# A change to a kernel

A Trainium2 kernel in raw Bass. Each change is traced through the code before it is run; then its result is given, and at the end why.

## The inputs

The reference program's inputs, by name, type and shape:

~~~text
L0_attn_x: float32 [8, 256, 128]
L0_attn_in_w: float32 [256, 128]
L0_attn_in_b: float32 [256]
L0_attn_conv_w: float32 [256, 1, 4]
L0_attn_conv_b: float32 [256]
L0_attn_xp_w: float32 [32, 256]
L0_attn_xp_b: float32 [32]
L0_attn_out_w: float32 [128, 16]
L0_attn_out_b: float32 [128]
L0_ffn_w1_w: float32 [512, 128]
L0_ffn_w1_s: float32 [512]
L0_ffn_w2_w: float32 [512, 128]
L0_ffn_w2_s: float32 [512]
L0_ffn_h1_w: float32 [512, 512]
L0_ffn_h1_s: float32 [512]
L0_ffn_h2_w: float32 [512, 512]
L0_ffn_h2_s: float32 [512]
L0_ffn_w3_w: float32 [128, 512]
L0_ffn_w3_s: float32 [128]
L1_attn_wq: float32 [128, 1024]
L1_attn_wk: float32 [128, 1024]
L1_attn_wv: float32 [128, 1024]
L1_attn_wo: float32 [1024, 128]
L1_attn_W1: float32 [16, 64, 64]
L1_attn_b1: float32 [16, 1, 64]
L1_attn_theta: float32 [16, 64, 1]
L1_attn_theta_bias: float32 [16, 1, 1]
L1_attn_alpha: float32 [64]
L1_attn_gamma: float32 [16, 1, 64]
L1_attn_beta: float32 [16, 1, 64]
L1_ffn_gate_w: float32 [8, 128]
L1_ffn_gate_b: float32 [8]
L1_ffn_w1: float32 [8, 128, 512]
L1_ffn_b1: float32 [8, 512]
L1_ffn_w2: float32 [8, 512, 128]
L1_ffn_b2: float32 [8, 128]
L1_ffn_sw1: float32 [128, 512]
L1_ffn_sb1: float32 [512]
L1_ffn_sw2: float32 [512, 128]
L1_ffn_sb2: float32 [128]
~~~

## The kernel

This version passes the check below. Parts that the changes do not touch are left out, as marked.

~~~python
# ... lines 1 to 3 stand in the diff
F32 = mybir.dt.float32
F32R = mybir.dt.float32r
U32 = mybir.dt.uint32
ALU = mybir.AluOpType
ACT = mybir.ActivationFunctionType
AX_X = mybir.AxisListType.X
P = 128
BATCH, SEQ, D = 8, 256, 128
TOK = BATCH * SEQ
NB = 512
NBLK = TOK // NB
# ... lines 15 to 17 left out
DI, NST, TAPS = 256, 16, 4
DC = DI // P
PAD = TAPS - 1
NH, HD, CH = 16, 64, 64
NCH = SEQ // CH
NQ = NH // 2
QD = NQ * HD
EXP = 8
NE = EXP + 1
# ... lines 27 to 39 stand in the diff
M_CENTER, M_MEAN, M_NEG, M_IDENT = range(4)
class Signal:
    def __init__(self, sem, per):
        self.sem, self.per = sem, per
# ... lines 44 to 47 left out
def build(nc, a, out):
    with ExitStack() as ctx:
        def sb(name, shape, dt=F32):
            return ctx.enter_context(nc.sbuf_tensor(name, shape, dt))
        def sem(name):
            return ctx.enter_context(nc.semaphore(name))
# ... lines 54 to 62 left out
        def mat(n):
            return mats[:, n * P:(n + 1) * P]
        def col(name, k=0, n=1, rows=P):
            return cols[0:rows, COLS[name][0] + k:COLS[name][0] + k + n]
# ... lines 67 to 71 left out
        wq = sb("wq", [P, 2, NH * HD], F32R)
        wk = sb("wk", [P, 2, NH * HD], F32R)
        wt = sb("wt", [P, 2, NH * HD], F32R)
        sw1 = sb("sw1", [P, HID])
        xb_s = sb("xb_s", [P, 2, NB], F32R)
# ... lines 77 to 89 stand in the diff
        w_th, gate_w = gw[:, 0:NH], gw[:, NH:NH + EXP]
        wqo = sb("wqo", [P, D])
        w_init = sb("w_init", [P, QD])
        e_init = sb("e_init", [P, NH * HD])
        gg = sb("gg", [P, NH * HD])
        gb = got[:, 0].rearrange("p k d -> p (k d)")
        xb_t = sb("xb_t", [P, 2, NB], F32R)
# ... lines 97 to 129 left out
        xp_w = xg[:, 1].rearrange("p t d -> p (t d)")[:, 0:DC * 96].rearrange("p (k n) -> p k n", k=DC)
        xp_b = small[0:96, 378:379]
        out_w = xgT[0:NST, 1, P:P + D]
        pstat = small[:, 0:16]
        dev = small[:, 64:80]
        be_wo = small[:, 381:382]
        eps_ln = small[:, 379:381]
# ... lines 137 to 143 stand in the diff
        idf = scratch[:, 896:928].rearrange("p (j e) -> p j e", e=2)
        tsum = scratch[:, 928:944].rearrange("p (j e) -> p j e", e=1)
# ... lines 146 to 148 left out
        table = acc[:, 0:QUADS * 4 * KC * EXP]
        all_ones, lower = acc[:, 0:P], acc[:, P:2 * P]
        ahead, full = acc[:, 1280:1408], acc[:, 1408:1536]
        rows, steps, ends, tiles, bases = (acc[:, 1536 + n:1536 + n + w] for n, w in (
            (0, 4 * QUADS), (64, NT), (80, EXP), (88, EXP), (96, EXP)))
# ... lines 154 to 160 stand in the diff
        WBUF = 5
        def shared(i):
            return got[:, i // 2].rearrange("p k d -> p (k d)")[:, i % 2 * NB:(i % 2 + 1) * NB]
        def wbuf(k):
            n = k % WBUF
            return wtile[:, n] if n < 3 else got[:, n - 1].rearrange("p (a k) d -> p a (k d)", a=2)
# ... lines 167 to 174 stand in the diff
        PREP = 18
        CLOADS = 15 * 16
# ... lines 177 to 204 left out
        x_st = [sem("x_st" + str(i)) for i in range(NBLK)]
        x_ld = sem("x_ld")
        b_cld = signal("b_cld", 16)
# ... lines 208 to 215 stand in the diff
        z_ve = signal("z_ve", 2 * NCH)
        z_r = signal("z_r", 2 * NCH)
# ... lines 218 to 231 left out
        s_out, s_in, s_add = sem("s_out"), sem("s_in"), sem("s_add")
# ... lines 233 to 268 left out
        slot_no = {k: n for n, (k, _, _) in enumerate(slots)}
        last_slot = {n % 7: (s, v) for n, (_, s, v) in enumerate(slots)}
        def slot_bank(*key):
            return bank(2) if key == ("norm", 1, NBLK - 1) else bank(slot_no[key] % 7)
        RING0 = 4
        ring = []
        def ring_pair(kind, i, c, who):
            ring.extend(((kind, i, (c, p)), who) for p in range(2))
        def ring_each(kind, i, who):
            ring.extend(((kind, i, q), who) for q in range(NQ))
# ... lines 279 to 289 stand in the diff
        def ring_tiles(steps):
            for k in steps:
                if k == 0:
                    ring.append((("qt", 0, 0), r_act))
                if k >= 2:
                    ring.append((("y", k - 2, 0), r_act))
                if (k + 1) % 4 == 0 and k + 1 < TILES:
# ... lines 297 to 348 left out
        taken_no = {}
# ... lines 350 to 371 left out
        def _(sp):
# ... lines 373 to 401 left out
            sp.dma_start(wkT, a["wkT"]).then_inc(ld_c, 16)
            sp.dma_start(sw2[:, :, :], a["mw2"][:, EXP * KC:, :]).then_inc(ld_m, 16)
# ... lines 404 to 410 stand in the diff
            sp.wait_ge(b_ctc, 1)
            sp.dma_start(comb_dram, combT_all).then_inc(c_st, 16)
            sp.wait_ge(c_st, 16)
            def comb_of(i):
                if i:
                    sp.wait_ge(t_out.sem, t_out.at(i - 1, 1))
                sp.dma_start(combT[:, :].rearrange("e (j t) -> e j t", t=P),
                             comb_by_e[:, i * NCH:(i + 1) * NCH, :]).then_inc(b_cld.sem, 16)
# ... lines 419 to 424 stand in the diff
                if k >= WBUF:
                    sp.wait_ge(r_pe, ring_no["y", k - WBUF, 0] + 1)
                e = sp.value_load(tile_e[0:1, k:k + 1], min_val=0, max_val=EXP - 1)
                sp.dma_start(wbuf(k)[:, 0], a["mw1"][:, bass.ds(e, 1), :]).then_inc(w_ld[k % WBUF], 16)
                sp.dma_start(wbuf(k)[:, 1].rearrange("p (k d) -> p k d", d=D),
                             a["mw2"].rearrange("p (e k) d -> p e k d", k=KC)[:, bass.ds(e, 1)])\
                    .then_inc(w_ld[k % WBUF], 16)
# ... lines 432 to 437 left out
            sp.wait_ge(x_sc, 2 * NT * 16)
            slots_in(0)
            for k in range(WBUF):
                weights_in(k)
            slots_in(1)
            for k in range(TILES):
                n = k // 4
                if k + WBUF < TILES:
# ... lines 446 to 458 stand in the diff
                elif i + 1 < NBLK:
                    sp.wait_ge(f_add, i)
                else:
                    sp.wait_ge(t_res.sem, t_res.at(i, 1))
                sp.dma_start(out[:, i * NB:(i + 1) * NB], acc[:, i * NB:(i + 1) * NB]).then_inc(t_dma, 16)
            sp.wait_ge(t_dma, NBLK * 16)
        @block.gpsimd
        def _(pool):
# ... lines 467 to 470 left out
            pool.memset(zeros, 0.0).then_inc(zeroed, 1)
# ... lines 472 to 484 left out
            def step(ins):
                done[0] += 1
                ins.then_inc(p_pool, 1)
# ... lines 488 to 500 left out
            def split_tokens(i):
                pool.tensor_copy(xb_s[:, 0], xn[:, i * NB:(i + 1) * NB]).then_inc(b_xs.sem, 1)
                pool.wait_ge(b_xs.sem, b_xs.at(i, 1))
                pool.tensor_tensor(xb_s[:, 1], xn[:, i * NB:(i + 1) * NB], xb_s[:, 0],
                                   ALU.subtract).then_inc(b_xs.sem, 1)
                pool.tensor_scalar(xb_t[:, 0], xn[:, i * NB:(i + 1) * NB], 1.0, None, ALU.add).then_inc(b_xs.sem, 1)
                pool.wait_ge(b_xs.sem, b_xs.at(i, 3))
                pool.tensor_scalar(x_less[:, :], xb_t[:, 0], 1.0, None, ALU.subtract).then_inc(b_xs.sem, 1)
                pool.wait_ge(b_xs.sem, b_xs.at(i, 4))
                pool.tensor_tensor(xb_t[:, 1], xn[:, i * NB:(i + 1) * NB], x_less[:, :],
                                   ALU.subtract).then_inc(b_xs.sem, 1)
            def query_deviations(i, c):
                for p in range(2):
# ... lines 514 to 546 stand in the diff
            split_tokens(0)
            spreads(1, 2)
            spreads(1, 3)
            for i in range(NBLK):
                for c in range(NCH):
# ... lines 552 to 558 left out
                    pool.tensor_tensor(small[:, 64:80], small[:, 16:32],
                                       eta_all[:, (i * NCH + c) * NH:(i * NCH + c + 1) * NH], ALU.mult).then_inc(z_ce, 1)
# ... lines 561 to 572 left out
        def _(pe):
            def open_slot(*key):
                n = slot_no[key]
                if n >= 7:
                    _, s, v = slots[n - 7]
                    pe.wait_ge(s, v)
                return slot_bank(*key)
            def centre(turn, i):
# ... lines 581 to 589 left out
                pe.matmul(bank(7), mat(M_CENTER), x_sb[:, blk(i)], start=True, stop=True).then_inc(ln_centred, 1)
            def squares_mean(turn, i):
# ... lines 592 to 597 left out
                for j in range(NB // P):
                    mm = pe.matmul(to[:, j:j + 1], lsq[:, j * P:(j + 1) * P], mats[:, M_MEAN * P:M_MEAN * P + 1],
                                   start=True, stop=True)
                mm.then_inc(ln_var, 1)
            def spread_over(turn, i):
                pe.wait_ge(ln_dg, norm_no[turn, i] + 1)
                pe.matmul(slot_bank("norm", turn, i), mat(M_MEAN), lsq, start=True, stop=True).then_inc(ln_bc, 1)
            def gates(to, a, z):
                for j in range(a, z):
                    mm = pe.matmul(to[:, (j - a) * (NH + EXP):(j - a + 1) * (NH + EXP)], xn[:, j * P:(j + 1) * P],
                                   gw[:, :], start=True, stop=True)
                mm.then_inc(b_gate, 1)
            def state_inputs(i):
                pe.wait_ge(a_hs.sem, a_hs.at(i, DC))
                to = open_slot("xp", i, 0)[0:96]
                for k in range(DC):
                    mm = pe.matmul(to, xp_w[:, k], hs[:, k], start=(k == 0), stop=(k == DC - 1))
                mm.then_inc(a_xp.sem, 1)
            def folded_weights():
# ... lines 617 to 622 left out
                for q in range(NQ):
                    mm = pe.matmul(to[:, 2 * P:2 * P + NH].rearrange("p (h q) -> p q h", h=2)[:, q],
                                   wkT[:, q], col("theta", 2 * q, 2), start=True, stop=True)
                mm.then_inc(p_pe, 1)
# ... lines 627 to 636 left out
            for i in range(NBLK):
# ... lines 638 to 652 left out
                for k in range(KC):
                    pe.wait_ge(a_u.sem, a_u.at(i, k + 1))
                    for m in range(KC):
                        mm = pe.matmul(to[m], h1[:, k, m * P:(m + 1) * P], u0[:, k],
# ... lines 657 to 663 left out
                for k in range(KC):
                    pe.wait_ge(a_g1.sem, a_g1.at(i, k + 1))
                    for m in range(KC):
                        mm = pe.matmul(to[m], h2[:, k, m * P:(m + 1) * P], g1[:, k],
                                       start=(k == 0), stop=(k == KC - 1), skip_group_check=True)
                        if k == KC - 1:
                            mm.then_inc(a_h2.sem, 1)
# ... lines 671 to 681 left out
                for k in range(KC):
                    pe.wait_ge(a_g2.sem, a_g2.at(i, k + 1))
                    mm = pe.matmul(to, w3[:, k], g2[:, k], start=(k == 0), stop=(k == KC - 1))
                mm.then_inc(a_w3.sem, 1)
# ... lines 686 to 697 left out
            def free(kind, i, which):
                n = ring_no[kind, i, which]
                if n >= 3:
                    k, who = ring[n - 3]
                    pe.wait_ge(who, taken_no[k])
# ... lines 703 to 705 left out
            def product(to, left, right):
                for n, (l, r) in enumerate(((0, 0), (1, 0), (0, 1))):
                    mm = pe.matmul(to, left(l), right(r), start=(n == 0), stop=(n == 2))
                return mm
# ... lines 710 to 724 left out
            def turn(kind, i, c, pair):
                for s in range(2):
                    to = free(kind, i, (c, s))
                    for n in range(4):
                        mm = pe.transpose(to[:, n * P:(n + 1) * P], pair(4 * s + n), mat(M_IDENT))
                    mm.then_inc(r_pe, 1)
# ... lines 731 to 740 left out
            def shared_down(i):
                if i:
                    pe.wait_ge(s_in, i)
                pe.wait_ge(r_act, taken_no["su", i, KC - 1])
                pe.wait_ge(ld_m, 16)
                pe.matmul(bank(7), wqo[:, :], xn[:, i * NB:(i + 1) * NB], start=True, stop=False, skip_group_check=True)
                for f in range(KC):
                    mm = pe.matmul(bank(7), sw2[:, f], hid[:, f], start=False, stop=(f == KC - 1),
                                   skip_group_check=True)
                mm.then_inc(s_out, 1)
            def slots_turned(n):
# ... lines 752 to 758 stand in the diff
                pe.wait_ge(r_act, taken_no["qt", n, 0])
                pe.wait_ge(w_ld[k % WBUF], 32 * (k // WBUF + 1))
                to = free("mu", k, 0)
                for f in range(KC):
                    mm = pe.matmul(to[:, f * P:(f + 1) * P], wbuf(k)[:, 0, f * P:(f + 1) * P],
                                   xgT[:, n % 2, t * P:(t + 1) * P], start=True, stop=True)
                mm.then_inc(r_pe, 1)
            def tile_down(k):
                pe.wait_ge(r_act, taken_no["mu", k, 0])
                to = free("y", k, 0)
                for f in range(KC):
                    mm = pe.matmul(to[:, 0:P], hidt[:, k % 2, f], wbuf(k)[:, 1, f * P:(f + 1) * P],
                                   start=(f == 0), stop=(f == KC - 1))
                mm.then_inc(r_pe, 1)
# ... lines 773 to 783 left out
            def through(to, x, w, i, c, done, first):
                if not first:
                    pe.wait_ge(r_dve, taken_no["w", i, (c if done is q_pe else c - 1, 1)])
                pe.wait_ge(z_bias, 4 * (biased[0] + biased[2]))
                for p in range(2):
                    for q in range(NQ):
                        for b in range(BPB):
# ... lines 791 to 793 left out
                            mm = pe.matmul(ps[64 * b:64 * b + 64, at:at + HD], x[r, q, fr:fr + CH],
                                           w(r, b, q), start=False, stop=True, skip_group_check=True)
                    mm.then_inc(done.sem, 1)
# ... lines 797 to 811 left out
            def keys_through(i, c):
                if c:
                    through(0, xkT, lambda r, b, q: wst[r, b, q * HD:(q + 1) * HD], i, c, z_pe, False)
                else:
                    pe.wait_ge(r_act, taken_no["k", i, NQ - 1])
# ... lines 817 to 823 left out
            def queries_through(i, c):
                if c == 0:
                    pe.wait_ge(r_act, taken_no["q", i, NQ - 1])
                through(2, xqT, lambda r, b, q: wst[r, b, q * HD:(q + 1) * HD], i, c, q_pe, False)
            def updates(i, c):
                pe.wait_ge(r_act, taken_no["kt", i, (c, 1)])
                to = [free("w", i, (c, b)) for b in range(BPB)]
                pe.wait_ge(z_eg.sem, z_eg.at(i, 2 * c + 2))
                for b in range(BPB):
                    for q in range(NQ):
                        for p in range(2):
# ... lines 835 to 837 left out
                            mm = pe.matmul(to[b][64 * p:64 * p + 64, q * HD:(q + 1) * HD],
                                           ktok[r, nat], eg[r, par], start=True, stop=True,
                                           skip_group_check=True)
                    mm.then_inc(r_pe, 1)
# ... lines 842 to 848 left out
            def project_rest(i, a, z):
                pe.wait_ge(r_act, taken_no["v", i, (z - 1, 1)])
                for q in range(NQ):
                    mm = pe.matmul(bank(7)[:, a * P:z * P], wo[:, q], xqT[:, q, a * P:z * P], start=False,
                                   stop=(q == NQ - 1),
                                   skip_group_check=True)
# ... lines 855 to 861 stand in the diff
                return mm
            def routed_out(b):
# ... lines 864 to 868 left out
            def tokens_turned(g):
                to = free("x", 0, g)
                for n in range(4):
                    mm = pe.transpose(to[:, n * P:(n + 1) * P], xn[:, (4 * g + n) * P:(4 * g + n + 1) * P],
                                      mat(M_IDENT))
                mm.then_inc(r_pe, 1)
# ... lines 875 to 880 left out
            def shares_turned():
                pe.wait_ge(b_comb, 1)
                pe.transpose(bank(3)[:, 3 * P:4 * P], comb_all, mat(M_IDENT)).then_inc(b_ct, 1)
# ... lines 884 to 983 left out
        def _(act):
# ... lines 985 to 1001 left out
            for i in range(NBLK):
# ... lines 1003 to 1009 left out
                for m in range(KC):
# ... lines 1011 to 1013 left out
                    act.activation(u0[:, m], slot_bank("w1", i, m), ACT.Silu,
                                   scale=col("w1_s", m)).then_inc(a_silu.sem, 1)
                squared(*ahead_of[0])
                for m in range(KC):
                    act.wait_ge(a_h1.sem, a_h1.at(i, m + 1))
                    act.activation(g1[:, m], slot_bank("h1", i, m), ACT.Gelu,
                                   scale=col("h1_s", m)).then_inc(a_g1.sem, 1)
                spread_in(*ahead_of[0])
                for m in range(DC):
                    act.wait_ge(a_conv.sem, a_conv.at(i, m + 1))
                    act.activation(hs[:, m], conv[:, m], ACT.Silu, bias=col("conv_b", m)).then_inc(a_hs.sem, 1)
# ... lines 1025 to 1029 left out
                act.activation(ssm[0:NST, 1], xp[32:32 + NST], ACT.Identity, bias=xp_b[32:32 + NST]).then_inc(a_ex.sem, 1)
                act.activation(ssm[0:NST, 0], xp[0:NST], ACT.Exp, bias=xp_b[0:NST]).then_inc(a_ex.sem, 1)
                act.activation(ssm[0:NST, 2], xp[64:64 + NST], ACT.Copy).then_inc(a_ex.sem, 1)
                act.wait_ge(a_ex.sem, a_ex.at(i, 1))
                act.activation(ssm[0:NST, 3], ssm[0:NST, 1], ACT.Tanh, scale=0.5).then_inc(a_ex.sem, 1)
                act.wait_ge(a_ex.sem, a_ex.at(i, 2))
                act.activation(ssm[0:NST, 0], ssm[0:NST, 0], ACT.Exp, scale=-1.0).then_inc(a_ex.sem, 1)
# ... lines 1037 to 1040 left out
                for m in range(KC):
                    act.wait_ge(a_h2.sem, a_h2.at(i, m + 1))
                    act.activation(g2[:, m], slot_bank("h2", i, m), ACT.Gelu,
                                   scale=col("h2_s", m)).then_inc(a_g2.sem, 1)
                if len(ahead_of) == 2:
                    spread_in(*ahead_of[1])
                if i == 2:
                    for p in range(2):
                        act.wait_ge(p_pe, p + 2)
                        act.activation(wt[:, 0, p * QD:(p + 1) * QD], slot_bank("wt", 0, p), ACT.Copy).then_inc(w_hi, 1)
            act.wait_ge(p_dve, PREP)
            def take(kind, i, which):
                act.wait_ge(r_pe, ring_no[kind, i, which] + 1)
                return bank(ring_bank((kind, i, which)))
            def keys_in(i, a=0, z=NQ):
                for q in range(a, z):
# ... lines 1057 to 1059 left out
                    act.activation(xkT[:, q], src, ACT.Copy).then_inc(r_act, 1)
            def queries_in(i):
                for q in range(NQ):
                    src = take("q", i, q)
                    act.wait_ge(t_out.sem, t_out.before(i, 1))
                    act.activation(xqT[:, q], src, ACT.Copy).then_inc(r_act, 1)
            def keys_by_token(i, c):
                for p in range(2):
# ... lines 1068 to 1070 left out
                    act.activation(ktok[:, p * QD:(p + 1) * QD], src, ACT.Copy).then_inc(r_act, 1)
            def queries_turned(i, c):
                for s in range(2):
                    act.activation(xqT[:, 4 * s:4 * s + 4, c * P:(c + 1) * P],
                                   take("v", i, (c, s)).rearrange("p (q t) -> p q t", q=4),
                                   ACT.Copy).then_inc(r_act, 1)
            def key_squares(i, c):
                for p in range(2):
                    act.wait_ge(z_pe.sem, z_pe.at(i, 2 * c + p + 1))
                    act.wait_ge(z_eg.sem, z_eg.at(i, 2 * c) if c else z_eg.before(i, 2 * NCH))
                    act.activation(squares(p), qd(bank(p)), ACT.Square, scale=0.125).then_inc(z_sq.sem, 1)
# ... lines 1082 to 1086 left out
            def shared_in(i):
                act.wait_ge(s_out, i + 1)
                act.activation(shared(i), bank(7), ACT.Copy).then_inc(s_in, 1)
            def shared_gelus(i, a=0, z=KC):
                if i and a == 0:
                    act.wait_ge(s_out, i)
                for f in range(a, z):
                    act.activation(hid[:, f], take("su", i, f), ACT.Gelu,
                                   bias=col("b1", EXP * KC + f)).then_inc(r_act, 1)
            def slots_back(n):
# ... lines 1097 to 1099 left out
                act.activation(xgT[:, n % 2], src, ACT.Copy).then_inc(r_act, 1)
            def tile_gelus(k):
# ... lines 1102 to 1106 left out
                for f in range(KC):
                    ins = act.activation(hidt[:, k % 2, f], src[:, f * P:(f + 1) * P], ACT.Gelu,
                                         bias=b1t[:, k * KC + f:k * KC + f + 1])
# ... lines 1110 to 1118 stand in the diff
                        slots_back(0)
                    if k >= 2:
                        tile_back(k - 2)
                    if (k + 1) % 4 == 0 and k + 1 < TILES:
# ... lines 1123 to 1134 stand in the diff
                    if i == 0 and c < 2:
                        for j in range(2):
                            act.wait_ge(x_st[2 * c + j], 16)
                    if c >= 2:
                        act.wait_ge(z_eg.sem, z_eg.at(i, 2 * c - 2))
                    else:
# ... lines 1141 to 1147 stand in the diff
            squared(1, NBLK - 1)
            keys_in(0, 3, NQ)
# ... lines 1150 to 1156 left out
            for i in range(NBLK):
# ... lines 1158 to 1170 left out
                if i == 0:
                    act.wait_ge(b_ct, 1)
                    act.activation(combT_all, bank(3)[:, 3 * P:4 * P], ACT.Copy).then_inc(b_ctc, 1)
# ... lines 1174 to 1176 left out
                    queries_turned(i - 1, 3)
                tiles(steps_of(i, 1, 0, 1))
                queries_in(i)
                if i == 0:
                    act.wait_ge(c_st, 16)
                query_squares(i, 0)
                if i == 0:
                    shared_gelus(2)
                    shared_in(2)
                tiles(steps_of(i, 1, 1, 9))
# ... lines 1187 to 1193 left out
                query_squares(i, 1)
                tiles(steps_of(i, 2, 1, 4))
# ... lines 1196 to 1203 stand in the diff
                tiles(steps_of(i, 3, 0, 1))
# ... lines 1205 to 1214 stand in the diff
                    targets_in(i + 1, 0)
                    key_squares(i + 1, 0)
# ... lines 1217 to 1221 left out
        def _(dve):
            tt, ts, stt = dve.tensor_tensor, dve.tensor_scalar, dve.scalar_tensor_tensor
# ... lines 1224 to 1226 left out
            def diagonals(turn, i):
                dve.wait_ge(ln_rs, norm_no[turn, i] + 1)
                for j in range(NB // P):
                    ins = ts(lsq[:, j * P:(j + 1) * P], mat(M_IDENT), dev[:, j:j + 1], float(P), ALU.mult, ALU.mult)
                ins.then_inc(ln_dg, 1)
            def normalised(turn, i):
                dve.wait_ge(ln_rb, norm_no[turn, i] + 1)
                o = xn[:, blk(i)]
                if turn:
                    tt(by_chunk(o), by_batch(bank(7)), by_batch(lsq), ALU.mult).then_inc(ln_out.sem, 1)
                else:
                    tt(o, bank(7), lsq, ALU.mult).then_inc(ln_out.sem, 1)
            done = [0]
            def step(ins):
                done[0] += 1
                ins.then_inc(p_dve, 1)
# ... lines 1243 to 1251 left out
            def scaled_weights():
                for q in range(NQ):
                    ins = ts(wo[:, q], wo[:, q], col("gamma", q), None, ALU.mult)
# ... lines 1255 to 1281 left out
            def best_two(n, a, z):
# ... lines 1283 to 1285 left out
                for j in range(a, z):
                    ins = dve.max(top[:, 8 * j:8 * j + 8], score[:, 8 * j:8 * j + 8])
                link(ins)
                for j in range(a, z):
                    ins = dve.max_index(at_idx[:, j], top[:, 8 * j:8 * j + 8], score[:, 8 * j:8 * j + 8])
                link(ins)
            n_steps = [0]
            def link(ins):
                n_steps[0] += 1
                ins.then_inc(b_step, 1)
                dve.wait_ge(b_step, n_steps[0])
# ... lines 1297 to 1301 left out
            for i in range(NBLK):
# ... lines 1303 to 1307 left out
                for m in range(DC):
# ... lines 1309 to 1312 left out
                    for t in range(1, TAPS):
                        dve.wait_ge(a_step, i * (DC * (TAPS - 1)) + (m * (TAPS - 1) + t))
                        ins = stt(o, hpad[:, m, :, t:t + SEQ], col("conv_w", m * TAPS + t), o, ALU.mult, ALU.add)
# ... lines 1316 to 1367 left out
            def take(kind, i, which):
                dve.wait_ge(r_pe, ring_no[kind, i, which] + 1)
                return bank(ring_bank((kind, i, which)))
# ... lines 1371 to 1393 left out
            def finish(i):
# ... lines 1395 to 1397 left out
                for b in range(BPB):
                    ins = stt(o[:, b], by_chunk(bank(7))[:, b], be_wo[:, 0:1], o[:, b], ALU.add, ALU.add)
# ... lines 1400 to 1416 left out
            def gradients(i, c, past):
                half = (slice(0, QD), slice(QD, 2 * QD))
                eight = (slice(0, 8), slice(8, 16))
                def normal(p):
                    dve.wait_ge(z_r.sem, z_r.at(i, 2 * c + p + 1))
                    tt(qd(xh[:, half[p]]), qd(bank(p)), over_d(rr[:, eight[p]]), ALU.mult).then_inc(z_xh.sem, 1)
# ... lines 1423 to 1425 left out
                def shifted(p):
                    dve.wait_ge(r_act, taken_no["t", i, (c, p)])
# ... lines 1428 to 1441 left out
                def stepped(p):
                    tt(qd(eg[:, half[p]]), qd(gx[:, half[p]]), over_d(ce[:, eight[p]]), ALU.mult).then_inc(z_eg.sem, 1)
                def totalled(p):
# ... lines 1445 to 1448 left out
                    if p == 0:
                        tt(esum[:, ev], past_sum[:, ev], eg[:, ev], ALU.add).then_inc(z_es.sem, 1)
                    else:
                        tt(half_of(esum, 0), half_of(past_sum, 0), half_of(eg, 1), ALU.add)
                        tt(half_of(esum, 1), half_of(past_sum, 1), half_of(eg, 0), ALU.add).then_inc(z_es.sem, 1)
# ... lines 1454 to 1495 left out
            t3 = top.rearrange("p (j e) -> p j e", e=EXP)
# ... lines 1497 to 1501 left out
            for n, hot in ((0, first), (1, second)):
                ins = tt(hot, nos.unsqueeze(1).to_broadcast([P, NT, EXP]),
                         idf[:, :, n:n + 1].to_broadcast([P, NT, EXP]), ALU.is_equal)
            link(ins)
            link(tt(mask.rearrange("p (e j) -> p j e", e=EXP), first, second, ALU.add))
            link(dve.tensor_tensor_scan(within, ahead, mask, 0.0, ALU.mult, ALU.add))
            tt(ahead, within, mask, ALU.subtract).then_inc(b_mask, 1)
# ... lines 1509 to 1514 stand in the diff
                return t.unsqueeze(2).to_broadcast([P, EXP, n])
            dve.wait_ge(b_rank, 1)
            link(tt(by_expert(full), per_expert(bank(2)[:, P:P + EXP], NT),
                    steps.unsqueeze(1).to_broadcast([P, EXP, NT]), ALU.is_gt))
            link(dve.tensor_reduce(tiles, by_expert(full), AX_X, ALU.add))
            link(dve.tensor_tensor_scan(ends, all_ones[:, 0:EXP], tiles, 0.0, ALU.mult, ALU.add))
            link(tt(bases, ends, tiles, ALU.subtract))
            link(stt(by_expert(slot), per_expert(bases, NT), float(P), by_expert(bank(2)[:, 0:P]), ALU.mult, ALU.add))
            slot_of = slot.rearrange("p (e j) -> p j e", e=EXP)
            for n, hot in ((0, first), (1, second)):
                ins = tt(placed[:, n * P:(n + 1) * P].rearrange("p (j e) -> p j e", e=EXP), hot, slot_of, ALU.mult)
            link(ins)
            link(dve.tensor_reduce(posf, placed.rearrange("p (s j e) -> p (s j) e", s=2, e=EXP), AX_X, ALU.add))
            dve.tensor_copy(pos[:, :], posf).then_inc(b_pos, 1)
# ... lines 1529 to 1538 stand in the diff
            by_tile = matched.rearrange("p (t e) -> p t e", e=EXP)
            tables = table.rearrange("p (t f e) -> p t f e", f=KC, e=EXP)
            def over_e(t):
                return t.unsqueeze(2).to_broadcast([P, 4 * QUADS, EXP])
            def tile_experts():
                link(tt(by_tile, over_e(rows), ends.unsqueeze(1).to_broadcast([P, 4 * QUADS, EXP]), ALU.is_gt))
                link(dve.tensor_reduce(expert_of, by_tile, AX_X, ALU.add))
# ... lines 1546 to 1548 left out
            def tile_products(*fs):
                for f in fs:
                    ins = tt(tables[:, :, f], by_tile,
# ... lines 1552 to 1597 left out
def kernel(**v):
# ... lines 1599 to 1618 left out
    packed = {
# ... lines 1620 to 1625 left out
        "b1": np.concatenate([E("b1").reshape(EXP * KC, P), E("sb1").reshape(KC, P)]).T,
        "sb2": E("sb2").reshape(1, P).T,
        "alpha": np.tile(T("alpha"), 2).reshape(P, 1),
# ... lines 1629 to 1634 stand in the diff
    for name, x in packed.items():
        at, n = COLS[name]
# ... lines 1637 to 1672 left out
~~~

## The check

Each version is built for the chip and then run in the instruction-level simulator with its race detector on. The run must end, and the outputs must be finite and agree with the reference within bounds. A version can fail by a data race, a semaphore race, a deadlock, NaN or inf, wrong values, a read of memory that it has not written, or a refusal by the build. The simulator fills memory that was never written with NaN and refuses most reads of bytes that still belong to an earlier tile. The race detector takes semaphore waits and drains, with what follows from them, as order. Queue order serves between TensorE's matmuls and transposes, except in the row-tile case below; on another engine it does not order a compute instruction's write after an earlier compute instruction's read, whatever the distance. It also counts as data races, when nothing orders them, two engines on one PSUM bank and 32-partition quadrant, reads included; two matmuls from different row tiles of one tiling mode into one bank and quadrant; and two Pool instructions in which different Q7 cores both read or both write the same 16 partitions, the cores being counted from each operand's start partition. A wait on an engine's compute instruction covers its earlier compute instructions. Most reads of SBUF or PSUM bytes last written under another tensor's name are refused, padding included.

## Change 1, to the kernel above

~~~diff
--- before.py
+++ after.py
@@ -1,3 +1,4 @@
+import itertools
 from contextlib import ExitStack
 import concourse.bass as bass
 from concourse import mybir
@@ -27,13 +28,14 @@
 NT = TOK // P
 QUADS = 10
 SLOTS = QUADS * 4 * P
+ROW = D + 2
 LN_EPS, TTT_EPS, TOPK_EPS = 1e-5, 1e-6, 1e-6
 COLS = {}
 _at = 0
 for _name, _n in (("in_b", DC), ("conv_w", DC * TAPS), ("conv_b", DC), ("w1_s", KC), ("w2_s", KC),
                   ("h1_s", KC), ("h2_s", KC), ("w3_s", 1), ("out_b", 1), ("gamma", NQ), ("beta", NQ),
                   ("b1", NE * KC), ("sb2", 1), ("theta", 2 * NQ), ("alpha", 1), ("inv_index", 1),
-                  ("theta_bias", NH), ("gate_b", EXP), ("expert_no", EXP)):
+                  ("theta_bias", NH), ("gate_b", EXP), ("expert_no", EXP), ("row_no", NT), ("spare_row", 4 * QUADS)):
     COLS[_name] = (_at, _n)
     _at += _n
 NCOLS = _at
@@ -77,13 +79,16 @@
         wo = sb("wo", [P, NQ, D])
         sw2 = sb("sw2", [P, KC, D])
         wtile = sb("wtile", [P, 3, 2, HID])
-        xg = sb("xg", [P, 2, 4, D])
+        xg = sb("xg", [P, 2, 4, ROW])
         xgT = sb("xgT", [P, 2, NB])
         ybuf = sb("ybuf", [P, 2, 4, D])
         got = sb("got", [P, NBLK, 8, D])
         acc = sb("acc", [P, TOK])
         b1t = sb("b1t", [P, QUADS * 4 * KC])
         pos = sb("pos", [P, 2 * NT], U32)
+        slot_row = sb("slot_row", [P, QUADS * 4], U32)
+        slot_share = sb("slot_share", [P, QUADS * 4])
+        row_of = sb("row_of", [P, QUADS * 4])
         tile_e = sb("tile_e", [P, QUADS * 4], U32)
         mb2 = sb("mb2", [EXP, D])
         gw = sb("gw", [P, NH + EXP])
@@ -137,7 +142,7 @@
         lsq = got[:, 1].rearrange("p k d -> p (k d)")[:, 0:NB]
         scratch = got[:, 2].rearrange("p k d -> p (k d)")
         wqT, wkT = (wtile[:, n].rearrange("p a (k d) -> p (a k) d", d=D) for n in range(2))
-        xtok = wtile[:, 0:2].rearrange("p w a (k d) -> p (w a k) d", d=D)
+        xtok = wtile[:, :].rearrange("p w a n -> p (w a n)")[:, 0:NT * ROW].rearrange("p (j d) -> p j d", d=ROW)
         wk_f, wq_f, wv_f = sq2[:, :], sq[:, 0:NH * HD], wst[:, :, :].rearrange("p b n -> p (b n)")
         route = scratch[:, 0:NT * (NH + EXP)].rearrange("p (j w) -> p j w", j=NT)
         score, top, c1_all, idx = (scratch[:, 384 + 128 * n:512 + 128 * n] for n in range(4))
@@ -154,7 +159,7 @@
         expert_of, posf = acc[:, 1664:1664 + 4 * QUADS], sq2[:, 768:768 + 2 * NT]
         matched = acc[:, 1728:1728 + 4 * QUADS * EXP]
         share = small[:, 256:256 + 2 * NT]
-        zeros = ybuf[:, 1, 0]
+        zeros = ybuf[:, 1].rearrange("p t d -> p (t d)")[:, 0:ROW]
         ps = ctx.enter_context(nc.psum_tensor("ps", [P, 8 * NB], F32))
         def bank(n, rows=P, a0=0):
             return ps[a0:a0 + rows, n * NB:(n + 1) * NB]
@@ -167,8 +172,8 @@
         x_dram = nc.dram_tensor("x_dram", (P, TOK), F32, kind="Internal").ap()
         comb_dram = nc.dram_tensor("comb_dram", (NT * EXP, P), F32, kind="Internal").ap()
         comb_by_e = comb_dram.rearrange("(j e) t -> e j t", e=EXP)
-        xs_dram = nc.dram_tensor("xs_dram", (SLOTS, D), F32, kind="Internal").ap()
-        ys_dram = nc.dram_tensor("ys_dram", (SLOTS, D), F32, kind="Internal").ap()
+        xs_dram = nc.dram_tensor("xs_dram", (SLOTS, ROW), F32, kind="Internal").ap()
+        ys_dram = nc.dram_tensor("ys_dram", (SLOTS + 2 * TOK, D), F32, kind="Internal").ap()
         ld_x, ld_small, ld_a, ld_b, ld_c = (sem(n) for n in ("ld_x", "ld_small", "ld_a", "ld_b", "ld_c"))
         ld_m, ld_s, ld_xr = sem("ld_m"), sem("ld_s"), sem("ld_xr")
         P_POOL = 9
@@ -208,8 +213,8 @@
         b_mask, b_rank, b_pos, b_tile, b_bias = (sem(n) for n in ("b_mask", "b_rank", "b_pos", "b_tile", "b_bias"))
         zeroed, z_st = sem("zeroed"), sem("z_st")
         x_sc, g_ld = sem("x_sc"), [sem("g_ld" + str(b)) for b in range(NBLK)]
-        xg_ld, w_ld, y_st = ([sem(n + str(m)) for m in range(k)] for n, k in (("xg_ld", 2), ("w_ld", WBUF), ("y_st", 2)))
-        g_sc = sem("g_sc")
+        xg_ld, w_ld, y_sc = ([sem(n + str(m)) for m in range(k)] for n, k in (("xg_ld", 2), ("w_ld", WBUF), ("y_sc", 8)))
+        x_tag, b_tag = sem("x_tag"), sem("b_tag")
         r_pe, r_act, r_dve = sem("r_pe"), sem("r_act"), sem("r_dve")
         z_pe = signal("z_pe", 2 * NCH)
         z_sq = signal("z_sq", 2 * NCH)
@@ -279,11 +284,19 @@
         def ring_shared(i):
             ring.extend((("su", i, f), r_act) for f in range(KC))
         TILES = 4 * QUADS - 1
-        STEPS = {(0, 3): 5, (1, 0): 4, (1, 1): 1, (1, 2): 6, (1, 3): 5,
-                 (2, 0): 4, (2, 1): 1, (2, 2): 7, (2, 3): 5, (3, 0): 3}
+        STEPS = {(0, 3): 5, (1, 0): 4, (1, 1): 1, (1, 2): 6, (1, 3): 4,
+                 (2, 0): 4, (2, 1): 1, (2, 2): 6, (2, 3): 4, (3, 0): 6}
         assert sum(STEPS.values()) == TILES + 2
         def steps_before(i, c):
             return sum(n for at, n in STEPS.items() if at < (i, c))
+        def section_after(step):
+            return min(at for at in itertools.product(range(NBLK), range(NCH)) if steps_before(*at) > step)
+        tags_at, scatters_at = {}, {}
+        for n in range(QUADS):
+            tags_at.setdefault(max((0, 3), section_after(4 * n - 6)), []).append(n)
+        for k in range(TILES):
+            scatters_at.setdefault(section_after(k + 2), []).append(k)
+        assert max(STEPS.values()) < 8
         def steps_of(i, c, a, z):
             n, at = STEPS.get((i, c), 0), steps_before(i, c)
             return range(at + min(a, n), at + min(z, n))
@@ -404,7 +417,7 @@
             sp.dma_start(sw1[:, :], a["mw1"][:, EXP, :]).then_inc(ld_s, 16)
             sp.wait_ge(zeroed, 1)
             sp.dma_start(xs_dram.rearrange("(t p) d -> p t d", p=P),
-                         zeros.unsqueeze(1).to_broadcast([P, SLOTS // P, D])).then_inc(z_st, 16)
+                         zeros.unsqueeze(1).to_broadcast([P, SLOTS // P, ROW])).then_inc(z_st, 16)
             for i in range(NBLK):
                 sp.wait_ge(a_res.sem, a_res.at(i, 2))
                 sp.dma_start(x_dram[:, blk(i)], x_sb[:, blk(i)]).then_inc(x_st[i], 16)
@@ -419,6 +432,7 @@
             def slots_in(n):
                 if n >= 2:
                     sp.wait_ge(r_act, taken_no["qt", n - 2, 0])
+                    sp.wait_ge(b_tag, 3 * (n - 1))
                 sp.dma_start(xg[:, n % 2], xs_dram[n * 4 * P:(n + 1) * 4 * P].rearrange("(t p) d -> p t d", p=P))\
                     .then_inc(xg_ld[n % 2], 16)
             def weights_in(k):
@@ -446,13 +460,16 @@
                     weights_in(k + WBUF)
                 if k % 4 == 0 and n + 2 < QUADS:
                     slots_in(n + 2)
-                if k % 4 == 3 or k == TILES - 1:
-                    sp.wait_ge(r_act, taken_no["y", k, 0])
-                    sp.dma_start(ys_dram[n * 4 * P:(n + 1) * 4 * P].rearrange("(t p) d -> p t d", p=P),
-                                 ybuf[:, n % 2]).then_inc(y_st[n % 2], 16)
-                    if n in (3, 7):
-                        comb_of(1 if n == 3 else 2)
+                if k in (15, 31):
+                    comb_of(1 if k == 15 else 2)
             comb_of(3)
+            sp.wait_ge(s_add, NBLK)
+            for m in range(8):
+                sp.wait_ge(y_sc[m], 16 * len(range(m, TILES, 8)))
+            for b in range(NBLK):
+                sp.dma_start(got[:, b].rearrange("p (j s) d -> p j s d", s=2),
+                             ys_dram[SLOTS + 2 * NB * b:SLOTS + 2 * NB * (b + 1)].rearrange("(j p s) d -> p j s d", p=P, s=2))\
+                    .then_inc(g_ld[b], 16)
             for i in range(NBLK):
                 if i == 0:
                     sp.wait_ge(r_dve, taken_no["fin", i, 0])
@@ -514,33 +531,45 @@
                     pool.wait_ge(q_ve.sem, q_ve.at(i, 2 * c + p + 1))
                     pool.tensor_tensor(small[:, 240 + 8 * p:248 + 8 * p], small[:, 224 + 8 * p:232 + 8 * p],
                                        small[:, 384:392], ALU.pow).then_inc(q_r.sem, 1)
-            moved = {"out": 0, "in": 0}
-            def scatter_rows(count):
+            moved = [0]
+            def tagged(ins):
+                ins.then_inc(x_tag, 1)
+            def rows_out(count):
                 for _ in range(count):
-                    s, j = divmod(moved["out"], NT)
-                    moved["out"] += 1
-                    if s == 0 and j == 0:
-                        pool.wait_ge(z_st, 16)
-                        pool.wait_ge(b_pos, 1)
-                        pool.wait_ge(r_act, taken_no["x", 0, 3])
+                    s, j = divmod(moved[0], NT)
+                    moved[0] += 1
+                    if j == 0:
+                        if s:
+                            pool.wait_ge(x_sc, NT * 16)
+                            tagged(pool.tensor_scalar(xtok[:, :, D:D + 1], xtok[:, :, D:D + 1], 1.0, None, ALU.add))
+                        else:
+                            pool.wait_ge(z_st, 16)
+                            pool.wait_ge(b_pos, 1)
+                            pool.wait_ge(r_act, taken_no["x", 0, 3])
+                            tagged(pool.tensor_copy(xtok[:, :, D:D + 1], col("row_no", 0, NT).unsqueeze(2)))
+                        tagged(pool.tensor_copy(xtok[:, :, D + 1:ROW], share[:, s * NT:(s + 1) * NT].unsqueeze(2)))
+                        pool.wait_ge(x_tag, 2 * (s + 1))
                     pool.indirect_dma_start(xs_dram, bass.IndirectOffsetOnAxis(
                         ap=pos[:, s * NT + j:s * NT + j + 1], axis=0), xtok[:, j, :], None).then_inc(x_sc, 16)
-            def gather_rows(count):
-                for _ in range(count):
-                    b, k = divmod(moved["in"], 8)
-                    moved["in"] += 1
-                    at = (k % 2) * NT + b * 4 + k // 2
-                    if k == 0 and b == 0:
-                        pool.wait_ge(s_add, NBLK)
-                        for n in range(2):
-                            pool.wait_ge(y_st[n], QUADS // 2 * 16)
-                    pool.indirect_dma_start(got[:, b, k, :], None, ys_dram, bass.IndirectOffsetOnAxis(
-                        ap=pos[:, at:at + 1], axis=0)).then_inc(g_ld[b], 16)
+            def slot_tags(n):
+                pool.wait_ge(xg_ld[n % 2], 16 * (n // 2 + 1))
+                pool.tensor_tensor(row_of[:, 4 * n:4 * n + 4], xg[:, n % 2, :, D], col("spare_row", 4 * n, 4),
+                                   ALU.max).then_inc(b_tag, 1)
+                pool.wait_ge(b_tag, 3 * n + 1)
+                pool.tensor_copy(slot_row[:, 4 * n:4 * n + 4], row_of[:, 4 * n:4 * n + 4]).then_inc(b_tag, 1)
+                pool.tensor_copy(slot_share[:, 4 * n:4 * n + 4], xg[:, n % 2, :, D + 1]).then_inc(b_tag, 1)
+            def rows_back(k):
+                pool.wait_ge(b_tag, 3 * (k // 4 + 1))
+                pool.wait_ge(r_act, taken_no["y", k, 0])
+                pool.indirect_dma_start(ys_dram, bass.IndirectOffsetOnAxis(ap=slot_row[:, k:k + 1], axis=0),
+                                        ybuf[:, k // 4 % 2, k % 4], None).then_inc(y_sc[k % 8], 16)
             def rows(i, c):
                 if i == 0:
-                    scatter_rows((12, 12, 8, 0)[c])
-                if i == NBLK - 1:
-                    gather_rows((0, 14, 14, 4)[c])
+                    rows_out((12, 12, 8, 0)[c])
+                for n in tags_at.get((i, c), ()):
+                    slot_tags(n)
+                for k in scatters_at.get((i, c), ()):
+                    rows_back(k)
             for n in range(2, 6):
                 spreads(*norms[n])
             pool.wait_ge(ln_out.sem, ln_out.at(norm_no[1, 0], 1))
@@ -752,7 +781,7 @@
                 pe.wait_ge(xg_ld[n % 2], 16 * (n // 2 + 1))
                 to = free("qt", n, 0)
                 for t in range(4):
-                    mm = pe.transpose(to[:, t * P:(t + 1) * P], xg[:, n % 2, t], mat(M_IDENT))
+                    mm = pe.transpose(to[:, t * P:(t + 1) * P], xg[:, n % 2, t, 0:D], mat(M_IDENT))
                 mm.then_inc(r_pe, 1)
             def tile_up(k):
                 n, t = divmod(k, 4)
@@ -855,7 +884,7 @@
                 if z == NCH:
                     mm.then_inc(t_out.sem, 1)
             def routed_rows(to, b, first):
-                pe.wait_ge(g_sc, b + 1)
+                pe.wait_ge(g_ld[b], 16)
                 for k in range(8):
                     mm = pe.matmul(to[:, k // 2 * P:(k // 2 + 1) * P], got[:, b, k], mat(M_IDENT),
                                    start=(first and k % 2 == 0), stop=(first and k % 2 == 1), skip_group_check=not first)
@@ -1110,9 +1139,12 @@
                 ins.then_inc(r_act, 1)
             def tile_back(k):
                 n, t = divmod(k, 4)
-                if n >= 2 and t == 0:
-                    act.wait_ge(y_st[n % 2], n // 2 * 16)
-                act.activation(ybuf[:, n % 2, t], take("y", k, 0)[:, 0:P], ACT.Copy).then_inc(r_act, 1)
+                if t == 0:
+                    act.wait_ge(b_tag, 3 * (n + 1))
+                if k >= 8:
+                    act.wait_ge(y_sc[k % 8], k // 8 * 16)
+                act.activation(ybuf[:, n % 2, t], take("y", k, 0)[:, 0:P], ACT.Identity,
+                               scale=slot_share[:, k:k + 1]).then_inc(r_act, 1)
             def tiles(steps):
                 for k in steps:
                     if k == 0:
@@ -1123,12 +1155,6 @@
                         slots_back((k + 1) // 4)
                     if k < TILES:
                         tile_gelus(k)
-            def rows_scaled(b):
-                act.wait_ge(g_ld[b], 8 * 16)
-                for k in range(8):
-                    at = (k % 2) * NT + b * 4 + k // 2
-                    ins = act.activation(got[:, b, k], got[:, b, k], ACT.Identity, scale=share[:, at:at + 1])
-                ins.then_inc(g_sc, 1)
             def targets_in(i, c):
                 for p in range(2):
                     src = take("t", i, (c, p))
@@ -1141,7 +1167,7 @@
                         act.wait_ge(z_eg.sem, z_eg.before(i, 2 * NCH - 2 + 2 * c))
                     act.activation(ttok[:, c % 2, p * QD:(p + 1) * QD], src, ACT.Copy).then_inc(r_act, 1)
             def tokens_in(g):
-                act.activation(xtok[:, 4 * g:4 * g + 4].rearrange("p t d -> p (t d)"), take("x", 0, g),
+                act.activation(xtok[:, 4 * g:4 * g + 4, 0:D], take("x", 0, g).rearrange("p (t d) -> p t d", d=D),
                                ACT.Copy).then_inc(r_act, 1)
             act.wait_ge(a_w3.sem, a_w3.at(NBLK - 1, 1))
             keys_in(0, 0, 3)
@@ -1196,8 +1222,6 @@
                 targets_in(i, 3)
                 if i == 0:
                     shared_in(3)
-                if i == NBLK - 1:
-                    rows_scaled(0)
                 tiles(steps_of(i, 2, 4, 9))
                 key_squares(i, 3)
                 keys_by_token(i, 3)
@@ -1205,10 +1229,6 @@
                 queries_turned(i, 1)
                 query_squares(i, 2)
                 tiles(steps_of(i, 3, 1, 3))
-                if i == NBLK - 1:
-                    rows_scaled(1)
-                    rows_scaled(2)
-                    rows_scaled(3)
                 if i + 1 < NBLK:
                     keys_in(i + 1)
                     tiles(steps_of(i, 3, 3, 4))
@@ -1509,6 +1529,8 @@
             link(tt(tsum, t3[:, :, 0:1], t3[:, :, 1:2], ALU.add))
             link(ts(tsum, tsum, TOPK_EPS, None, ALU.add))
             link(dve.reciprocal(tsum, tsum))
+            share_of = share.rearrange("p (s j) -> p j s", s=2)
+            link(tt(share_of, t3[:, :, 0:2], tsum.to_broadcast([P, NT, 2]), ALU.mult))
             def by_expert(t):
                 return t.rearrange("p (e j) -> p e j", e=EXP)
             def per_expert(t, n):
@@ -1529,10 +1551,8 @@
             ts(eta_all.rearrange("p (j h) -> p j h", h=NH), route[:, :, 0:NH], 1.0, te, ALU.add, ALU.mult)\
                 .then_inc(b_eta, 1)
             def shared_out():
-                share_of = share.rearrange("p (s j) -> p j s", s=2)
                 comb = comb_all.rearrange("p (j e) -> p j e", e=EXP)
                 c1 = c1_all.rearrange("p (j e) -> p j e", e=EXP)
-                link(tt(share_of, t3[:, :, 0:2], tsum.to_broadcast([P, NT, 2]), ALU.mult))
                 tt(comb, first, share_of[:, :, 0:1].to_broadcast([P, NT, EXP]), ALU.mult)
                 link(tt(c1, second, share_of[:, :, 1:2].to_broadcast([P, NT, EXP]), ALU.mult))
                 tt(comb, comb, c1, ALU.add).then_inc(b_comb, 1)
@@ -1629,6 +1649,8 @@
         "inv_index": np.tile(f(1) / np.arange(1, CH + 1, dtype=f), 2).reshape(P, 1),
         "theta_bias": np.broadcast_to(T("theta_bias").reshape(NQ, 2).T.reshape(1, NH), (P, NH)),
         "gate_b": np.broadcast_to(E("gate_b").reshape(1, EXP), (P, EXP)),
+        "row_no": 2 * (P * np.arange(NT, dtype=f)[None] + np.arange(P, dtype=f)[:, None]) + SLOTS,
+        "spare_row": P * np.arange(4 * QUADS, dtype=f)[None] + np.arange(P, dtype=f)[:, None],
         "expert_no": np.broadcast_to(np.arange(EXP, dtype=f).reshape(1, EXP), (P, EXP)),
     }
     cols = np.zeros((P, NCOLS), f)
~~~

### Trace

1. The diff, hunk by hunk.
- `itertools` is imported and `ROW = D + 2` = 130 is added. `COLS` gains `row_no` (16) and `spare_row` (40).
- `xg` grows to 130-wide rows. `slot_row`, `slot_share` and `row_of` are new [P, 40] tensors.
- `xtok` becomes 16 rows of 130 over all of `wtile`. `zeros` becomes 130 floats of `ybuf[:, 1]`.
- `xs_dram` is 130 wide. `ys_dram` has 5120 + 4096 rows.
- `y_st` and `g_sc` leave; `y_sc[0..7]`, `x_tag` and `b_tag` come.
- `STEPS` is redistributed; `section_after`, `tags_at` and `scatters_at` are new.
- SP: `slots_in` gains a `b_tag` wait, the y stores go, and four final loads of `got` come.
- Pool: `rows_out`, `slot_tags` and `rows_back` replace the scatter and gather helpers.
- PE: the transpose reads `0:D`, and `routed_rows` waits on `g_ld`.
- ACT: `tile_back` scales, `rows_scaled` goes, `tokens_in` is reshaped.
- DVE: `share_of` is computed earlier. Host: two columns are packed.

2. Space and shapes. `xtok` needs 16*130 = 2080 floats. The old `xtok` split `wtile[:, 0:2]` into 16 rows of 128, so `HID` is 512 and `wtile` holds 3072. The last 32 floats enter `wtile[:, 2]`. Its next printed writer is `weights_in(2)`, after `sp.wait_ge(x_sc, 2 * NT * 16)`, which closes that side. Earlier users of `wtile[:, 2]` are not printed. SBUF growth is 64 + 480 + 224 bytes, which is small.

3. Can `rows_out` send a half-written tag? At s=0, j=0 it waits for `z_st`, `b_pos` and the last token copy, then copies `row_no` and `share`, and waits `x_tag` >= 2. At s=1 it waits `x_sc` >= 256; exactly 16 DMAs have been issued, so all have landed. It adds 1.0 in place, copies the second shares, and waits `x_tag` >= 4. All Pool operands start at partition 0, so each core keeps its own partitions. The columns written by ACT (`0:D`) are disjoint from D and D+1.

4. Is `share` ready? The new `link(tt(share_of, ...))` waits on its own `b_step` and precedes the instruction that raises `b_pos`. Its inputs `t3` and `tsum` are linked. Whether anything else uses `small[:, 256:288]` at that time is in left-out lines.

5. Row numbers. A token 128j+p gets 5120 + 2(128j+p) + s, from 5120 to 9215, exact in fp32. Empty slots carry 0 from the zero fill, and `ALU.max` with 128t+p gives a distinct spare row below 5120. `xg` holds row 512n+128t+p at (p, t), matching `spare_row` column 4n+t. Every index is thus unique and in bounds. At most 32+7 = 39 tiles carry tokens, which equals `TILES`, so all 4096 upper rows are written.

6. `b_tag` values. For n=0: 1, then 3; n=4: 13, then 15; n=9: 28, then 30. The middle wait `3 * n + 1` equals all increments issued so far, so the prior copies count too. `slots_in(n)` waits 3(n-1), which covers the reads for n-2 before its `xg` buffer is replaced. `qt` n-2 covers the PE read. The next increment of `xg_ld` is gated by both readers, so Pool's new wait has no ambiguous increment.

7. `ybuf` reuse. Tile 8 reuses tile 0's place and waits `y_sc[0]` >= 16; tile 38 waits `y_sc[6]` >= 64, meaning tiles 6, 14, 22, 30. One scatter per semaphore is in flight, since `rows_back(k)` follows `y` k, which follows that wait. Tile 4 overwrites `zeros` only after `b_tag`, behind Pool's `z_st` wait. `slot_share` is guarded by the t=0 wait.

8. Does the new schedule lock? Steps before sections: (1,0) 5, (1,1) 9, (1,2) 10, (1,3) 16, (2,0) 20, (2,1) 24, (2,2) 25, (2,3) 31, (3,0) 35, (3,1) 41. The sum is 41 = `TILES + 2`.
- Tags 0 and 1 fall in (0,3); `tile_back(0)` is step 2, index 2 of that section. On ACT, `key_squares(i, 3)` and `query_squares(i, 2)` both precede `steps_of(i, 3, 1, 3)`, so Pool's section work on chunk 3 does not need that step through those.
- Tags 4 and 5 and scatters 8 to 13 fall in (1,3). `tile_back(16)`, step 18, needs tag 4 and scatter 8, again index 2. Slots 5 load after `y` 12, step 14, which is in (1,2), and after tags 3 in (1,1).
- Tags 8 and 9 fall in (2,3). Slots 9 load after `y` 28 (step 30) and tags 7 in (2,1).
- In (3,0), `y` 37 at step 39 needs scatter 29, also in Pool's (3,0). `key_squares(i + 1, 0)` sits at the end of block 2, ahead of it.
The exact position of `rows(i, c)` in Pool's loop and the groups for c=0 on PE and ACT are left out, including whether they reach six steps.

9. Does `comb_of` stall SP? At k=15 it follows `weights_in(20)`, hence `y` 15, step 17, index 1 of (1,3) both before and after. At k=31 it follows `y` 31, step 33: formerly index 0 of (2,3), now index 2. Where PE first waits on that `b_cld` is not printed. `comb_of(3)` merely loses a wait on `y` 38, and the copy it makes does not touch `ybuf`.

10. Final loads into `got`. The removed gather waited on `s_add` and `y_st`; SP now waits `s_add` and `y_sc[m]` >= 16*len(range(m, 39, 8)), 80 for m 0 to 6 and 64 for m=7. The Trainium skill's DMA page says only the full increment means landed, and these are full totals. The last scatters imply all `y` copies, so the PE has finished reading `got[:, 2]` and `got[:, 3]` as weights. The source "(j p s)" gives row 2(512b+128j+p)+s at k=2j+s, the pairing the old `at` used. `routed_rows` waits `g_ld[b]` >= 16, one DMA each. Pool's last scatters sit in (3,1), so SP is not waiting on the output it feeds.

11. Operands. `ACT.Identity` with a [P,1] scale reads PSUM and writes SBUF, which is legal. Pool never touches PSUM. The shares multiply y before the scatter, equal to the removed scaling, and both expert rows are still summed by PE.

12. Weighing. No printed line gives a certain fault. The riskiest new access is the write of `ybuf` under in-flight scatters together with the cross-engine wait it brings; `act.wait_ge(y_sc[k % 8], k // 8 * 16)` closes the data side, and the section bound under 8 supports progress. The remaining risk is a deadlock from unseen placement, or an overlap in `small` or `wtile[:, 2]`. The forecast is that the version will pass.

Verdict before the run: it passes the check (chance of passing: 76 in 100).

### Result

The version was refused by the build.

~~~text
AssertionError: tensor_tensor on nc.gpsimd: max with in0 dt.float32, in1 dt.float32 and out dt.float32 has no Pool-engine datapath: with a floating-point out the Pool engine runs only pow, or add, subtract and mult on floating-point inputs (neuron-cc: NCC_IBIR766 "the Pool engine only supports pow/add/subtract/mult for float TensorTensor", or NCC_IXCG966 / NCC_IXCG083 when in0 is a 32- or 64-bit integer); use nc.vector.tensor_tensor
  line 482, in build: @block.gpsimd
  line 592, in _: rows(i, c)
  line 570, in rows: slot_tags(n)
  line 556, in slot_tags: pool.tensor_tensor(row_of[:, 4 * n:4 * n + 4], xg[:, n % 2, :, D], col("spare_row", 4 * n, 4),
~~~

## Trying a fix

The build refuses `slot_tags`: its `pool.tensor_tensor(row_of..., ALU.max)` has float32 inputs and output, and for a float output the Pool engine runs only pow, or add, subtract and mult. The change brought in this `max` to choose between a token's row, at least 5120, and the spare row 128t+p of an empty slot, whose tag is 0. A repair that stays on Pool has to make that choice with arithmetic Pool has. The sender knows its slot from `pos`, and that number equals `spare_row` at the receiver. If the tag carries the output row minus the slot, adding `spare_row` restores the output row, while an empty slot's 0 gives the spare row. Moving the `max` to DVE would need new cross-engine waits. No other printed Pool `tensor_tensor` uses a refused operation.

~~~diff
--- before.py
+++ after.py
@@ -542,12 +542,17 @@
                         if s:
                             pool.wait_ge(x_sc, NT * 16)
-                            tagged(pool.tensor_scalar(xtok[:, :, D:D + 1], xtok[:, :, D:D + 1], 1.0, None, ALU.add))
+                            pool.wait_ge(x_tag, 4)
                         else:
                             pool.wait_ge(z_st, 16)
                             pool.wait_ge(b_pos, 1)
                             pool.wait_ge(r_act, taken_no["x", 0, 3])
-                            tagged(pool.tensor_copy(xtok[:, :, D:D + 1], col("row_no", 0, NT).unsqueeze(2)))
+                        tagged(pool.tensor_copy(xtok[:, :, D:D + 1], pos[:, s * NT:(s + 1) * NT].unsqueeze(2)))
+                        pool.wait_ge(x_tag, 4 * s + 1)
+                        tagged(pool.tensor_scalar(xtok[:, :, D:D + 1], xtok[:, :, D:D + 1], float(s), None, ALU.subtract))
+                        pool.wait_ge(x_tag, 4 * s + 2)
+                        tagged(pool.tensor_tensor(xtok[:, :, D:D + 1], col("row_no", 0, NT).unsqueeze(2),
+                                                  xtok[:, :, D:D + 1], ALU.subtract))
                         tagged(pool.tensor_copy(xtok[:, :, D + 1:ROW], share[:, s * NT:(s + 1) * NT].unsqueeze(2)))
-                        pool.wait_ge(x_tag, 2 * (s + 1))
+                        pool.wait_ge(x_tag, 4 * (s + 1))
                     pool.indirect_dma_start(xs_dram, bass.IndirectOffsetOnAxis(
                         ap=pos[:, s * NT + j:s * NT + j + 1], axis=0), xtok[:, j, :], None).then_inc(x_sc, 16)
@@ -555,5 +560,5 @@
                 pool.wait_ge(xg_ld[n % 2], 16 * (n // 2 + 1))
                 pool.tensor_tensor(row_of[:, 4 * n:4 * n + 4], xg[:, n % 2, :, D], col("spare_row", 4 * n, 4),
-                                   ALU.max).then_inc(b_tag, 1)
+                                   ALU.add).then_inc(b_tag, 1)
                 pool.wait_ge(b_tag, 3 * n + 1)
                 pool.tensor_copy(slot_row[:, 4 * n:4 * n + 4], row_of[:, 4 * n:4 * n + 4]).then_inc(b_tag, 1)
~~~

Every Pool `tensor_tensor` of the change is now a float add or subtract. The tag is row + s - slot, all exact in fp32, and adding `spare_row` returns row + s. `x_tag` reaches 4 per half, each wait counting all increments issued so far. New risks are the U32 to fp32 copy of `pos` on Pool and a misplaced count. Faults hidden behind the refusal weigh more: the PE, ACT and DVE hunks and the new schedule have not run yet. Chance of passing: 70 in 100.

The patched version passed the check.

The run confirms that the build accepts these Pool operations and that the new encoding passes the simulator, with the PE, ACT and DVE hunks and the new schedule; the patched version was not run on a chip. The fault is cured, and the change's aim is kept. The first half subtracts 0.0, and the added `pool.wait_ge(x_tag, 4)` repeats the wait that ended the first half, so neither is needed.

## Why change 1 failed

The deciding rule is the build's list of Pool `tensor_tensor` operations for a floating-point output; it is known here from the message. Before the change nothing broke it: the printed Pool `tensor_tensor` calls used subtract, mult and pow, and no tag had to be chosen on Pool, because the rows were gathered back directly through `pos`.

On a chip. The build refuses this version, so no program exists and nothing reaches a chip.

The trace in hindsight. Step 11 left the gap, though what it states holds. Headed "Operands", it checked the ACT scale and that "Pool never touches PSUM", but did not test the operation of each new Pool instruction. Step 5 had used `ALU.max` for its value alone, taking it for granted that the engine has it. Step 12's sentence "No printed line gives a certain fault" is false, since the printed `ALU.max` line is refused, and its forecast of a pass was wrong.

The printed code showed the operation, the engine and the types: `xg` and `row_of` take the default `dt=F32`. The printed Pool `tensor_tensor` calls of the passing kernel use only subtract, mult and pow, which made `max` a newcomer to be questioned. That it is refused had to be known from the build's rules.

The counts of steps 5 to 8 and the growth in step 2 hold on recount: 39 tiles, 41 steps, the `b_tag` values, the `y_sc` waits and 64 + 480 + 224 bytes. They concern order, tile counts and space, and could not reveal a refused operation.

To carry over. When a change gives the Pool engine a tensor_tensor, check the operation and the dtypes as well as the memories: with a floating-point output the build accepts only pow, or add, subtract and mult on floating-point inputs.
